# A change to a kernel

A Trainium2 kernel in raw Bass. Each change is traced through the code before it is run; then its result is given, and at the end why.

## The inputs

From the reference program:

~~~python
kernel_name = 'mk_hybrid_d1_jaxref_r8_5a811f'
~~~

The reference program's inputs, by name, type and shape:

~~~text
L0_attn_a_u: float32 [16, 256, 128]
L0_attn_a_w_in: float32 [128, 384]
L0_attn_a_b_in: float32 [384]
L0_attn_a_sf_w: float32 [384, 3]
L0_attn_a_sf_b: float32 [384]
L0_attn_a_f_w1: float32 [3, 64]
L0_attn_a_f_b1: float32 [64]
L0_attn_a_freq1: float32 [64]
L0_attn_a_f_w2: float32 [64, 64]
L0_attn_a_f_b2: float32 [64]
L0_attn_a_freq2: float32 [64]
L0_attn_a_f_w3: float32 [64, 64]
L0_attn_a_f_b3: float32 [64]
L0_attn_a_freq3: float32 [64]
L0_attn_a_f_wout: float32 [64, 128]
L0_attn_a_filt_bias: float32 [128]
L0_attn_a_w_out: float32 [128, 128]
L0_attn_a_b_out: float32 [128]
L0_attn_b_w_attn: float32 [128, 384]
L0_attn_b_w_proj: float32 [128, 128]
L0_ffn_gate_w: float32 [128, 8]
L0_ffn_sh_gate: float32 [128, 256]
L0_ffn_sh_up: float32 [128, 256]
L0_ffn_sh_down: float32 [256, 128]
L0_ffn_rt_gate: float32 [8, 128, 256]
L0_ffn_rt_up: float32 [8, 128, 256]
L0_ffn_rt_down: float32 [8, 256, 128]
~~~

## The kernel

This version passes the check below. Parts that the changes do not touch are left out, as marked.

~~~python
from contextlib import ExitStack
import numpy as np
import concourse.bass as bass
from concourse import mybir
F32 = mybir.dt.float32
BF16 = mybir.dt.bfloat16
I32 = mybir.dt.int32
U32 = mybir.dt.uint32
ALU = mybir.AluOpType
ACT = mybir.ActivationFunctionType
AX = mybir.AxisListType
P = 128
B, L, D = 16, 256, 128
TILES = B * L // P
PAIR = 4
PAIRS = TILES // PAIR
PT = PAIR * P
# ... lines 18 to 23 left out
E = 8
# ... lines 25 to 28 left out
RT = TILES + E - 1
RING = 6
BACK_PARTS = ((1, 7), (1,) * 8)
UP_BANKS = 4
# ... lines 33 to 42 stand in the diff
HC = 32
V_AT = HC - HD
V_N = HEADS * HC + V_AT
# ... lines 46 to 100 left out
def hybrid_block(nc, x, weights, filter_weights, f_w1, filt_bias, b_out, rt_gate, rt_up, rt_down,
                 tables, positions, out):
    with ExitStack() as ctx:
        def sb(name, shape, dt=F32):
            return ctx.enter_context(nc.sbuf_tensor(name, shape, dt))
        def sem(name):
            return ctx.enter_context(nc.semaphore(name))
        bank = [ctx.enter_context(nc.psum_tensor(f"bank{i}", [P, 512], F32)) for i in range(8)]
        sorted_rows = nc.dram_tensor("sorted_rows", [SORTED, D + 1], F32, kind="Internal").ap()
        routed = nc.dram_tensor("routed", [NO_TOKEN + RING * P, D], F32, kind="Internal").ap()
        residual = sb("residual", [P, TILES, D])
# ... lines 112 to 120 left out
        ident = table("identity")
# ... lines 122 to 146 left out
        mean_var = sb("mean_var", [P, TILES, 2])
        rstd = sb("rstd", [P, TILES])
# ... lines 149 to 155 left out
        wide = sb("wide", [P, TILES * D])
# ... lines 157 to 191 left out
        def norm_rstd(pool, ln, k):
# ... lines 193 to 196 left out
            pool.tensor_tensor(step_rstd[:, 0:n], step_rstd[:, 0:n], neg_half[:, 0:n], ALU.pow).then_inc(ln.rstd, 1)
        def norm_apply(dve, ln, k):
            n = ln.n
            dve.wait_ge(ln.rstd, 2 * k + 2)
            wait(dve, ln.turned, k)
            for j in range(n):
                t = bass.ds(k * n + j, 1)
                dve.tensor_scalar(normed[:, j, :], residual[:, t, :], step_stats[:, j, 0:1], step_rstd[:, j:j + 1],
                                  ALU.subtract, ALU.mult).then_inc(ln.normed, 1)
        def keep_stats(dve, m, first, n, added, count):
# ... lines 207 to 209 left out
            for j in range(n):
                dve.bn_stats(stats_kept[:, j, :], residual[:, first + j, :]).then_inc(e_bn, 1)
            dve.wait_ge(e_bn, at + n)
            for j in range(n):
                dve.bn_aggr(mean_var[:, first + j, :], stats_kept[:, j, :]).then_inc(e_aggr, 1)
        def kept_rstd(pool, m, first, n):
            at = m * TILES + first
            here = rstd[:, first:first + n]
            pool.wait_ge(e_aggr, at + n)
# ... lines 219 to 224 stand in the diff
            wait(pe, ln.copied, k)
            for j in range(n):
                turned = pe.transpose(into[:, j * P:(j + 1) * P], normed[:, j, :], ident)
            turned.then_inc(ln.turned, 1)
        ln_c = Norm("conv_ln", PAIR)
# ... lines 230 to 253 left out
        c_conv = sem("c_conv")
        c_value = sem("c_value")
        c_value_turned = sem("c_value_turned")
        c_value_copied = sem("c_value_copied")
        c_forward = sem("c_forward")
        c_prod = sem("c_prod")
        c_spect = sem("c_spect")
        c_inverse = sem("c_inverse")
        c_gated = sem("c_gated")
        c_out = sem("c_out")
        c_bias = sem("c_bias")
        c_added = sem("c_added")
        gates = wide[:]
        r_a = sb("r_a", [P, PAIR, E])
        r_b = sb("r_b", [P, PAIR, E])
        chosen = sb("chosen", [P, 2, PAIR + 1, E])
        chosen_b = sb("chosen_b", [P, 2, PAIR + 1, E], BF16)
        before_b = sb("before_b", [P, P], BF16)
        ones_b = sb("ones_b", [P, P], BF16)
        top = sb("top", [P, 2, PAIR])
        best = sb("best", [P, PAIR])
        half_top = sb("half_top", [P, 2, PAIR])
        score = sb("score", [P, TILES])
        place_f = sb("place_f", [P, PAIR])
        place = sb("place", [P, TILES], I32)
        zeros = sb("zeros", [P, BLANK_N])[:]
# ... lines 280 to 285 left out
        cmp_e = sb("cmp_e", [P, RT, E - 1])
        cmp_step = sb("cmp_step", [P, RT, E - 1])
# ... lines 288 to 290 left out
        tile_expert = sb("tile_expert", [P, RT], I32)
        tile_base = sb("tile_base", [P, RT], I32)
# ... lines 293 to 314 stand in the diff
            return down_banks[m]
        row_in = sb("row_in", [P, RING, D + 1])
        row_token = sb("row_token", [P, RING], I32)
        row_in_t = sb("row_in_t", [P, RING, P])
        row_silu = sb("row_silu", [P, RING, I])
# ... lines 320 to 331 stand in the diff
        e_sent = sem("e_sent")
        e_tiles = sem("e_tiles")
# ... lines 334 to 336 left out
        row_silued, row_acted, row_down = sem("row_silued"), sem("row_acted"), sem("row_down")
        row_weighted, row_tokened, row_copied_out = sem("row_weighted"), sem("row_tokened"), sem("row_copied_out")
# ... lines 339 to 350 stand in the diff
            return (RT * m + n) % RING
        def uses(m, n):
# ... lines 353 to 355 left out
        def pipelined(parts, n_items, ring=1, before=None, first=None):
            leads = [lead for lead, _ in parts]
            for n in range(-max(leads) if first is None else first, n_items - min(min(leads), 0)):
                if before and n in before:
                    before[n]()
                for lead, part in parts:
                    if 0 <= n + lead < n_items:
                        part((n + lead) // ring, (n + lead) % ring)
        def beside(when, ring=1):
            def part(i, r):
                if i * ring + r in when:
                    when[i * ring + r]()
            return part
        def each(part):
            return lambda i, r: part(i)
        AT = 2
# ... lines 372 to 418 left out
        a_added = sem("a_added")
# ... lines 420 to 426 left out
        expert_loads = [(experts_v[:, :, 0:I], rt_gate.rearrange("e p i -> p e i")),
                        (experts_v[:, :, I:2 * I], rt_up.rearrange("e p i -> p e i"))] + [
            (experts_v[:, :, 2 * I + i * D:2 * I + (i + 1) * D],
# ... lines 430 to 436 stand in the diff
                return rows[:, first:first + n, 0:D]
            return scores_odd[:].rearrange("p (t d) -> p t d", t=TILES)[:, first:first + n, :]
# ... lines 439 to 441 left out
        def routed_io(sp, m):
            sp.wait_ge(e_tiles, tabled_to("tile_base", m))
            sp.wait_ge(e_sent, 16 * TILES * (m + 1))
            for n in range(RT):
                r, N = slot(m, n), RT * m + n
                base = sp.value_load(tile_base[0:1, n:n + 1], min_val=0, max_val=SORTED - P)
                wait(sp, row_turned, N - RING + 1)
                wait(sp, row_tokened, N - RING + 1)
                sp.dma_start(row_in[:, r, :], sorted_rows[bass.ds(base, P), :]).then_inc(row_loaded[r], 16)
            for r in range(RING):
                sp.wait_ge(row_stored[r], 16 * slot_uses(m, r))
# ... lines 453 to 456 left out
        def _(sp):
            sp.dma_start(filter_sb[:], filter_weights).then_inc(filter_loaded, 16)
            sp.dma_start(ident, tables[:, 0:P]).then_inc(ident_loaded, 16)
            def load_x(n):
                a, b = x_parts[n:n + 2]
                sp.dma_start(residual[:, a:b, :], x_v[:, a:b, :]).then_inc(x_loaded[n], 16)
            load_x(0)
            load_x(1)
            sp.dma_start(tables_sb[:, at_dft], tables[:, at_dft]).then_inc(dft_loaded, 16)
            sp.dma_start(tables_sb[:, at_inverse], tables[:, at_inverse]).then_inc(inverse_loaded, 16)
            load_x(2)
            for dst, src in expert_loads:
                sp.dma_start(dst, src).then_inc(loaded_experts, 16)
            sp.wait_ge(const_made, CONSTS)
# ... lines 471 to 473 left out
            for k in range(PAIRS):
                sp.wait_ge(e_summed, B + k + 1)
                sp.dma_start(out_v[:, k * PAIR:(k + 1) * PAIR, :], residual[:, k * PAIR:(k + 1) * PAIR, :]
                             ).then_inc(stored, 16)
            sp.wait_ge(stored, 16 * PAIRS)
            sp.wait_ge(sorted_cleared, 16)
            sp.wait_ge(loaded_experts, 16 * len(expert_loads))
            sp.wait_ge(tables_loaded, 16)
        def experts_pool(pool, m):
# ... lines 483 to 489 stand in the diff
                for j in range(PAIR):
                    t = k * PAIR + j
                    pool.wait_ge(e_rows, TILES * m + t + 1)
                    pool.indirect_dma_start(
                        sorted_rows, bass.IndirectOffsetOnAxis(ap=place[:, t:t + 1].bitcast(U32), axis=0),
                        rows[:, t, :], None).then_inc(e_sent, 16)
            def result_rows():
                for n in range(RT):
                    r, N = slot(m, n), RT * m + n
                    pool.wait_ge(row_copied_out, N + 1)
                    pool.wait_ge(row_tokened, N + 1)
                    pool.indirect_dma_start(
                        routed, bass.IndirectOffsetOnAxis(ap=row_token[:, r:r + 1].bitcast(U32), axis=0),
                        row_out[:, r, :], None).then_inc(row_stored[r], 16)
            return pair_rstd, send_rows, result_rows
        @block.gpsimd
        def _(pool):
            pool.memset(held[:, 15:16], 0.0).then_inc(const_made, 1)
            pool.memset(neg_half[:], -0.5).then_inc(const_made, 1)
            pool.memset(zeros, 0.0).then_inc(const_made, 1)
# ... lines 510 to 516 left out
            def norm_rstd_c(k):
                norm_rstd(pool, ln_c, k)
                pool.wait_ge(ln_c.rstd, 2 * k + 2)
                pool.tensor_tensor(step_shift[:], step_stats[:, :, 0], step_rstd[:], ALU.mult).then_inc(c_shift, 1)
                pool.wait_ge(c_shift, 2 * k + 1)
                pool.tensor_tensor(step_shift[:], zeros[:, 0:PAIR], step_shift[:], ALU.subtract).then_inc(c_shift, 1)
            def spectrum_sums(k):
                wait(pool, c_inverse, k)
                pool.wait_ge(c_prod, 4 * k + 2)
                pool.tensor_tensor(spect_y[:, 0, :], prod[:, 0, :], prod[:, 1, :], ALU.subtract).then_inc(c_spect, 1)
                pool.wait_ge(c_prod, 4 * k + 4)
                pool.tensor_tensor(spect_y[:, 1, :], prod[:, 2, :], prod[:, 3, :], ALU.add).then_inc(c_spect, 1)
            def value(k):
                pool.wait_ge(c_conv, 3 * k + 2)
                wait(pool, c_value_turned, k)
                pool.tensor_tensor(value_c[:], conv_xv[:, 0, :], conv_xv[:, 1, :], ALU.mult).then_inc(c_value, 1)
            def out_bias(k):
                if k == 0:
                    pool.wait_ge(weights_loaded, 32)
                pool.wait_ge(ln_c.normed, PAIR * (k + 1))
                here = residual[:, bass.ds(k * PAIR, PAIR), :]
# ... lines 538 to 549 stand in the diff
                norm_rstd(pool, ln_a, 2 * i + r)
            def att_qz(i, r):
                b = 2 * i + r
                pool.wait_ge(a_k_sum, b + 1)
                wait(pool, a_values, b - 1)
                pool.tensor_tensor(qz[:, r, :], qk(b)[:, 0:L], k_sum, ALU.mult).then_inc(a_qz, 1)
            def att_by_head(i, r):
# ... lines 557 to 559 left out
                for j in range(IN_GROUP):
                    pool.tensor_scalar(q_by_head[:, r, j, :], qk(b)[:, 0:L], head_in_group[:, j:j + 1], 1.0,
                                       ALU.mult, ALU.mult).then_inc(a_by_head, 1)
# ... lines 563 to 573 left out
            pair_rstd, send_rows, result_rows = experts_pool(pool, 1)
# ... lines 575 to 579 left out
            def first_send():
                send_rows(0)
            def second_send():
                pair_rstd(6)
                send_rows(1)
# ... lines 585 to 587 left out
            for k in range(2, PAIRS):
                send_rows(k)
            result_rows()
        def mm(pe, out_, lhsT, rhs, start=True, stop=True, **kw):
            return pe.matmul(out_, lhsT, rhs, start=start, stop=stop, **kw)
        def experts_pe(pe, m):
            def turn(k):
                K = PAIRS * m + k
# ... lines 596 to 604 stand in the diff
                pe.wait_ge(e_copied, K + 1)
# ... lines 606 to 612 stand in the diff
                K = PAIRS * m + k
# ... lines 614 to 620 stand in the diff
                    last = mm(pe, rank_bank[m][:, j * E:PE_TILES], ones_b[:], of[:, 0:PE_TILES - j * E], start=False,
                              stop=(j == PAIR - 1), skip_group_check=True)
                if k == PAIRS - 1:
                    for t in range(PAIR + 1):
                        last = mm(pe, rank_bank[m][:, PE_TILES:PE_TILES + E], ones_b[:], of[:, t * E:(t + 1) * E],
                                  start=(t == 0), stop=(t == PAIR), skip_group_check=True)
                last.then_inc(e_ranked, 1)
            def up_half(k, b):
# ... lines 629 to 642 stand in the diff
                        last = mm(pe, down_bank(m, k)[:, j * P:(j + 1) * P], act_sh[:, K % 2, b, j * P:(j + 1) * P],
                                  shared_down[:, b, :], start=(b == 0 and j == 0), stop=(b == IB - 1),
                                  skip_group_check=True)
                last.then_inc(e_down, 1)
            def up(k):
                up_half(k, 0)
                up_half(k, 1)
# ... lines 650 to 676 left out
            def row_turn(n):
# ... lines 678 to 680 left out
                pe.transpose(row_turn_banks[m][n % 2][:, 0:P], row_in[:, r, 0:D], ident).then_inc(row_turned, 1)
            def row_up_(n):
# ... lines 683 to 686 left out
                if n == UP_BANKS - 1:
                    pe.wait_ge(e_added, PAIRS * m + LATER)
                for b in range(2 * IB):
                    last = mm(pe, row_up_banks[m][n % UP_BANKS][:, b * P:(b + 1) * P],
                              row_weights[:, N % WEIGHT_BUFS, b * P:(b + 1) * P], row_in_t[:, r, :])
                last.then_inc(row_up, 1)
            def row_down_(n):
                r, N = slot(m, n), RT * m + n
                expert = pe.value_load(tile_expert[0:1, n:n + 1], min_val=0, max_val=E - 1)
# ... lines 696 to 702 stand in the diff
            def row_tiles():
                pe.wait_ge(e_tiles, tabled_to("tile_expert", m))
                pipelined([(3, each(row_turn)), (2, each(row_up_)), (0, each(row_down_))], RT)
                pe.wait_ge(row_acted, RT * (m + 1))
                up(LATER)
                down(LATER)
                pe.wait_ge(row_copied_out, RT * (m + 1))
# ... lines 710 to 713 left out
        def _(pe):
# ... lines 715 to 748 left out
            def project(k):
# ... lines 750 to 755 left out
            def turn_value(k):
# ... lines 757 to 761 left out
            def forward(k):
# ... lines 763 to 772 left out
            def inverse(k):
# ... lines 774 to 786 left out
            def project_out(k):
                pe.wait_ge(c_gated, k + 1)
                wait(pe, c_added, k)
# ... lines 790 to 794 left out
            def conv_turn(k):
                wait(pe, c_value_copied, k - 1)
                if k == 0:
                    pe.wait_ge(ident_loaded, 16)
                norm_turn(pe, ln_c, k, bank[0])
            def tables_there():
                pe.wait_ge(const_made, CONSTS)
                pe.wait_ge(tables_loaded, 16)
            turn, gate, rank, up_half, pairs, row_tiles = experts_pe(pe, 0)
            def first_turn():
# ... lines 805 to 817 stand in the diff
            conv_turn(0)
            filter_out()
            project(0)
            spectrum_of_bias()
            for t in range(TAU):
# ... lines 823 to 838 stand in the diff
            def att_turn(i, r):
                wait(pe, a_v, 2 * i + r)
                norm_turn(pe, ln_a, 2 * i + r, bank[0])
            def att_project(i, r):
# ... lines 843 to 846 left out
                mm(pe, bank[1][:, L:2 * L], w_attn_sb[:, D:2 * D], normed_t[:, 0:L]).then_inc(a_proj, 1)
# ... lines 848 to 919 left out
            turn, gate, rank, up_half, pairs, row_tiles = experts_pe(pe, 1)
            def first_turn():
                turn(0)
            def first_gate():
# ... lines 924 to 928 left out
            def second_gate():
                gate(1)
                turn(2)
            def first_shared():
                up_half(0, 0)
                rank(1)
            def third_gate():
                gate(2)
                turn(3)
            def third_rank():
                rank(2)
            pipelined([(2, att_scores(0)), (0, beside({15: third_gate}, 2)), (0, att_out),
# ... lines 941 to 944 left out
                           (2, att_state), (2, att_den), (0, beside({13: first_turn}, 2))], B, 2)
            up_half(0, 1)
            pairs()
            row_tiles()
        def copy(act, out_, in_):
            return act.activation(out_, in_, ACT.Copy)
        def experts_act(act, m):
# ... lines 952 to 958 stand in the diff
                act.activation(half_top[:, K % 2, :], top[:, K % 2, :], ACT.Tanh, scale=0.5).then_inc(e_score, 1)
                act.wait_ge(e_score, 2 * K + 1)
                act.activation(score[:, k * PAIR:(k + 1) * PAIR], half_top[:, K % 2, :], ACT.Identity,
                               bias=held[:, 13:14], scale=0.5).then_inc(e_score, 1)
                act.wait_ge(e_score, 2 * K + 2)
                for j in range(PAIR):
                    t = k * PAIR + j
                    act.activation(rows[:, t, 0:D], normed_of[k % NORMED_BUFS][:, j, :], ACT.Identity,
                                   bias=held[:, 15:16], scale=score[:, t:t + 1]).then_inc(e_rows, 1)
            def silu_half(k, b):
                K = PAIRS * m + k
                act.wait_ge(e_up, IB * K + b + 1)
                wait(act, e_act, IB * (K - 1) + b + 1)
                act.activation(silu_sh[:, b, :], silu_bank(m, k, b)[:], ACT.Silu).then_inc(e_silu, 1)
# ... lines 973 to 975 left out
            def silu_table():
                act.wait_ge(const_made, CONSTS)
                act.activation(held[:, 14:15], held[:, 15:16], ACT.Silu)
# ... lines 979 to 997 left out
            def row_copy(n):
# ... lines 999 to 1001 left out
                copy(act, row_in_t[:, r, :], row_turn_banks[m][n % 2][:, 0:P]).then_inc(row_copied, 1)
            def row_silu_(n):
# ... lines 1004 to 1006 left out
                act.activation(row_silu[:, r, :], row_up_banks[m][n % UP_BANKS][:, 0:I], ACT.Silu).then_inc(row_silued, 1)
            def row_result(n):
# ... lines 1009 to 1015 stand in the diff
                    shared_silu(k)
            return silu_table, keep, scale_rows, silu_half, pairs, row_tiles
        @block.scalar
        def _(act):
# ... lines 1020 to 1030 left out
            def filter_sine(n):
                act.wait_ge(flt, FLT_LAYER * (n + 1) + 1)
                act.activation(filter_h[:], filter_r[:], ACT.Sin, scale=-TWO_PI_BELOW).then_inc(flt_act, 1)
            def copy_spectrum():
# ... lines 1035 to 1039 left out
            def copy_normed(k):
# ... lines 1041 to 1043 left out
            def conv_apply(k):
                act.wait_ge(c_shift, 2 * k + 2)
                wait(act, ln_c.turned, k)
                for j in range(PAIR):
                    act.activation(normed[:, j, :], residual[:, bass.ds(k * PAIR + j, 1), :].rearrange("p a d -> p (a d)"),
                                   ACT.Identity, bias=step_shift[:, j:j + 1], scale=step_rstd[:, j:j + 1]
                                   ).then_inc(ln_c.normed, 1)
            def copy_value(k):
                act.wait_ge(c_value_turned, k + 1)
                wait(act, c_forward, 2 * k)
                copy(act, value_t[:].rearrange("p j d -> p (j d)"), bank[0][:]).then_inc(c_value_copied, 1)
            def tap2(k):
                if k == 0:
                    act.wait_ge(edges_made, EDGE_STEPS)
                for n, g in enumerate(THIRDS):
                    act.wait_ge(c_proj, 3 * k + n + 1)
                    if g:
                        wait(act, c_value, k)
                        dst = conv_xv[:, g - 1, :]
                    else:
                        dst = gates[:, bass.ds(k * PT, PT)]
# ... lines 1065 to 1080 stand in the diff
            filter_sine(2)
            copy_normed(0)
# ... lines 1083 to 1091 stand in the diff
                b = 2 * i + r
                act.wait_ge(ln_a.turned, b + 1)
                wait(act, a_vproj, b)
                copy(act, normed_t[:, 0:L], bank[0][:, 0:L]).then_inc(ln_a.copied, 1)
            def att_apply(i, r):
                b = 2 * i + r
                act.wait_ge(a_shift, b + 1)
                wait(act, ln_a.turned, b)
                for j in range(AT):
                    act.activation(normed[:, j, :], residual[:, b * AT + j, :], ACT.Identity,
                                   bias=step_shift[:, j:j + 1], scale=step_rstd[:, j:j + 1]).then_inc(ln_a.normed, 1)
# ... lines 1103 to 1142 left out
            silu_table, keep, scale_rows, silu_half, pairs, row_tiles = experts_act(act, 1)
# ... lines 1144 to 1161 left out
        def experts_dve(dve, m):
            def bc(ap, axis, n):
                v = ap.unsqueeze(axis)
                shape = list(v.shape)
                shape[axis] = n
                return v.to_broadcast(shape)
# ... lines 1168 to 1173 stand in the diff
                for j in range(PAIR):
                    t = k * PAIR + j
                    dve.tensor_scalar(normed_of[k % NORMED_BUFS][:, j, :], residual[:, t, :], mean_var[:, t, 0:1],
                                      rstd[:, t:t + 1], ALU.subtract, ALU.mult).then_inc(e_normed, 1)
# ... lines 1178 to 1183 stand in the diff
                logits = logits_bank[m][:, 0:PE_TILES].rearrange("p (t e) -> p t e", e=E)
                if k == 0:
                    dve.tensor_copy(chosen[:, now, 0, :], region_share).then_inc(e_seeded, 1)
                    dve.wait_ge(e_seeded, m + 1)
                dve.wait_ge(e_logits, K + 1)
                wait(dve, e_score, 2 * (K - 1))
                routed_step("top", k, dve.tensor_reduce(top[:, now, :], logits, AX.X, ALU.max))
                routed_step("is_top", k, dve.tensor_tensor(r_a[:], logits, bc(top[:, now, :], 2, E), ALU.is_equal))
                routed_step("ranked_top", k, dve.tensor_tensor(r_b[:], r_a[:], bc(tie_rank, 1, PAIR), ALU.mult))
                routed_step("best", k, dve.tensor_reduce(best[:], r_b[:], AX.X, ALU.max))
                routed_step("chosen", k, dve.tensor_tensor(chosen[:, now, 1:PAIR + 1, :], r_b[:], bc(best[:], 2, E),
                                                           ALU.is_equal))
                wait(dve, e_ranked, K - 1)
                routed_step("chosen_b", k, dve.tensor_copy(chosen_b[:, now, :, :], chosen[:, now, :, :]))
                dve.tensor_reduce(chosen[:, then, 0, :], chosen[:, now, :, :].rearrange("p t e -> p e t"), AX.X,
                                  ALU.add).then_inc(e_route, 1)
            def find_place(k):
# ... lines 1201 to 1209 stand in the diff
            def tile_experts():
                steps = E - 1
                tabled_step("n_tok", dve.tensor_tensor(n_tok[:], rank_bank[m][:, PE_TILES:PE_TILES + E], region_start,
                                                       ALU.subtract))
                tabled_step("tiles_x", dve.tensor_scalar(n_tiles[:], n_tok[:], (P - 1) / 2, 1.0 / P, ALU.add, ALU.mult))
                tabled_step("tiles_round", dve.tensor_scalar(n_tiles[:], n_tiles[:], ROUND, None, ALU.add))
# ... lines 1216 to 1244 left out
            def gate_up(k, b):
                K = PAIRS * m + k
                dve.wait_ge(e_silu, IB * K + b + 1)
                wait(dve, e_down, K - 1)
                dve.tensor_tensor(act_sh[:, K % 2, b, :], silu_sh[:, b, :], up_bank(m, k, b)[:], ALU.mult
                                  ).then_inc(e_act, 1)
            def add_shared(k):
                dve.wait_ge(e_down, PAIRS * m + k + 1)
                here = residual[:, k * PAIR:(k + 1) * PAIR, :]
# ... lines 1254 to 1318 left out
        def add_routed(dve, m, first, n):
            part = part_of(m, first // PAIR)
            dve.wait_ge(e_back[m][part], 16 * BACK_PARTS[m][part])
            here = residual[:, first:first + n, :]
# ... lines 1323 to 1325 left out
        def _(dve):
# ... lines 1327 to 1369 left out
            def first_frequency():
# ... lines 1371 to 1374 left out
            def short_conv(k):
# ... lines 1376 to 1390 left out
            def products(k):
                wait(dve, c_spect, 2 * k)
                for n, (c, part) in enumerate(((0, 0), (1, 1), (1, 2), (0, 1))):
                    dve.wait_ge(c_forward, 2 * k + c + 1)
                    dve.tensor_tensor(
                        prod[:, n, :].rearrange("p (f b d) -> p f b d", f=FB, b=2),
                        bank[4 + c][:].rearrange("p (f b d) -> p f b d", f=FB, b=2),
                        spectrum[:, part, :, :].unsqueeze(2).to_broadcast([P, FB, 2, D]), ALU.mult).then_inc(c_prod, 1)
            def gate(k):
                dve.wait_ge(c_inverse, k + 1)
                wait(dve, c_out, k)
                dve.tensor_tensor(gated[:], bank[6][:], gates[:, bass.ds(k * PT, PT)], ALU.mult).then_inc(c_gated, 1)
            def add_conv(k):
                dve.wait_ge(c_out, k + 1)
                dve.wait_ge(c_bias, k + 1)
                here = residual[:, bass.ds(k * PAIR, PAIR), :]
                dve.tensor_tensor(here, here, bank[7][:].rearrange("p (j d) -> p j d", j=PAIR), ALU.add
                                  ).then_inc(c_added, 1)
            def conv_stats(k):
                keep_stats(dve, 0, k * PAIR, PAIR, c_added, k + 1)
            def conv_stats_in(k):
                dve.wait_ge(x_loaded[min(k, 2)], 16)
                norm_stats(dve, ln_c, k)
            def tables_there():
                dve.wait_ge(tables_loaded, 16)
# ... lines 1416 to 1432 stand in the diff
            filter_layer(1)
            short_conv_edges()
            filter_layer(2)
# ... lines 1436 to 1451 stand in the diff
            def att_in(i, r):
                b = 2 * i + r
                add_routed(dve, 0, b * AT, AT)
                norm_stats(dve, ln_a, b, e_summed)
            def att_shift(i, r):
                b = 2 * i + r
                dve.wait_ge(ln_a.rstd, 2 * b + 2)
                dve.scalar_tensor_tensor(step_shift[:, 0:AT], step_stats[:, 0:AT, 0], -1.0, step_rstd[:, 0:AT],
                                         ALU.mult, ALU.mult).then_inc(a_shift, 1)
            def att_feature_sum(i, r):
# ... lines 1462 to 1464 left out
                dve.scalar_tensor_tensor(qk(b), att_exp, 1.0, att_relu, ALU.min, ALU.add).then_inc(a_qk, 1)
            def att_k_sum(i, r):
# ... lines 1467 to 1469 left out
                dve.tensor_tensor_scan(k_sum, qk(b)[:, L:2 * L], zeros[:, 0:L], 0.0, ALU.add, ALU.add).then_inc(a_k_sum, 1)
# ... lines 1471 to 1500 left out
            def att_add(i, r):
                b = 2 * i + r
                dve.wait_ge(a_out, b + 1)
                here = residual[:, bass.ds(b * AT, AT), :]
# ... lines 1505 to 1513 left out
            apply_kept, choose, find_place, gate_up, add_shared, pairs, row_tiles = experts_dve(dve, 1)
            def first_applies():
                dve.wait_ge(ln_a.turned, B)
                apply_kept(0)
                apply_kept(1)
            def first_choice():
                choose(0)
                apply_kept(2)
            def first_place():
                find_place(0)
            def second_choice():
                choose(1)
            def second_place():
                find_place(1)
                apply_kept(3)
            def third_choice():
                choose(2)
# ... lines 1531 to 1586 left out
~~~

## The check

Each version is built for the chip and then run in the instruction-level simulator with its race detector on. The run must end, and the outputs must be finite and agree with the reference within bounds. A version can fail by a data race, a semaphore race, a deadlock, NaN or inf, wrong values, a read of memory that it has not written, or a refusal by the build. The simulator fills memory that was never written with NaN and refuses most reads of bytes that still belong to an earlier tile.

## Change 1, to the kernel above

~~~diff
--- before.py
+++ after.py
@@ -33,10 +33,12 @@
 WEIGHT_BUFS = 3
 REGION = TILES * P
 SORTED = -(-((E - 1) * REGION + RT * P) // (8 * P)) * 8 * P
-BLANK_N = 2 * (D + 1)
+BLANK_ROWS = 8
+BLANK_N = BLANK_ROWS * (D + 1)
 PE_TILES = PAIR * E
 NORMED_BUFS = 3
 LATER = PAIRS - 2
+EARLY = 3
 HEADS, HD = 16, 8
 GROUPS = 4
 IN_GROUP = HEADS // GROUPS
@@ -219,6 +221,13 @@
             pool.tensor_tensor(here, mean_var[:, first:first + n, 1], eps_tile[:, 0:n], ALU.add).then_inc(e_eps, n)
             pool.wait_ge(e_eps, at + n)
             pool.tensor_tensor(here, here, neg_half[:, 0:n], ALU.pow).then_inc(e_rstd, n)
+        def kept_shift(pool, k):
+            here = early_shift[:, k * PAIR:(k + 1) * PAIR]
+            pool.wait_ge(e_rstd, PAIR * (k + 1))
+            pool.tensor_tensor(here, mean_var[:, k * PAIR:(k + 1) * PAIR, 0], rstd[:, k * PAIR:(k + 1) * PAIR], ALU.mult
+                               ).then_inc(e_shift, 1)
+            pool.wait_ge(e_shift, 2 * k + 1)
+            pool.tensor_tensor(here, zeros[:, 0:PAIR], here, ALU.subtract).then_inc(e_shift, 1)
         def norm_turn(pe, ln, k, into):
             n = ln.n
             pe.wait_ge(ln.normed, n * (k + 1))
@@ -293,22 +302,23 @@
         silu_sh = sb("silu_sh", [P, IB, PT])
         act_sh = prod[:].rearrange("p (r i) t -> p r i t", r=2)
         normed_of = (normed, *(conv_xv[:, c, :].rearrange("p (j d) -> p j d", j=PAIR) for c in range(2)))
-        turn_bank = bank[0]
+        turn_banks = (bank[1], bank[0])
         logits_bank = (bank[2], bank[1])
         rank_bank = (bank[3], bank[4])
         silu_banks = ((bank[4], bank[6]), (bank[5], bank[7]))
-        up_banks = ((bank[5], bank[7]), (bank[6], bank[3]))
-        down_banks = (bank[1], bank[2])
-        row_turn_banks = ((bank[0], bank[2]), (bank[0], bank[1]))
-        row_up_banks = ((bank[3], bank[4], bank[5], bank[1]), (bank[4], bank[5], bank[3], bank[2]))
+        up_banks = ((bank[5], bank[0]), (bank[6], bank[3]))
+        down_banks = (bank[7], bank[2])
+        row_turn_banks = ((bank[1], bank[2]), (bank[0], bank[1]))
+        row_up_banks = ((bank[3], bank[4], bank[0], bank[7]), (bank[4], bank[5], bank[3], bank[2]))
+        row_down_banks = ((bank[5], bank[6]), (bank[6], bank[7]))
         def later(first, second, k, b):
             return (first if k == LATER else second)[b]
         def silu_bank(m, k, b):
-            r = row_up_banks[m]
-            return later((r[3], r[0]), (r[2], bank[6]), k, b) if k >= LATER else silu_banks[m][b]
+            r, d = row_up_banks[m], row_down_banks[m]
+            return later((r[3], r[0]), (r[2], d[0]), k, b) if k >= LATER else silu_banks[m][b]
         def up_bank(m, k, b):
-            t, r = row_turn_banks[m], row_up_banks[m]
-            return later((t[0], r[1]), (bank[7], r[3]), k, b) if k >= LATER else up_banks[m][b]
+            t, r, d = row_turn_banks[m], row_up_banks[m], row_down_banks[m]
+            return later((t[0], r[1]), (d[1], r[3]), k, b) if k >= LATER else up_banks[m][b]
         def down_bank(m, k):
             if k >= LATER:
                 return row_turn_banks[m][1] if k == LATER else row_up_banks[m][0]
@@ -320,12 +330,16 @@
         row_act = sb("row_act", [P, RING, I])
         row_weights = sb("row_weights", [P, WEIGHT_BUFS, 2 * I])
         row_out = sb("row_out", [P, RING, D])
-        normed_all = wide[:]
+        def normed_at(m, k):
+            return wide[:, k * PT:(k + 1) * PT]
+        early_shift = sb("early_shift", [P, EARLY * PAIR])
+        e_shift = sem("e_shift")
         e_bn, e_aggr, e_eps, e_rstd = sem("e_bn"), sem("e_aggr"), sem("e_eps"), sem("e_rstd")
         e_normed, e_turned, e_copied = sem("e_normed"), sem("e_turned"), sem("e_copied")
         e_logits = sem("e_logits")
         e_seeded = sem("e_seeded")
         e_route = sem("e_route")
+        e_placed = sem("e_placed")
         e_ranked = sem("e_ranked")
         e_score = sem("e_score")
         e_rows = sem("e_rows")
@@ -339,12 +353,15 @@
         row_stored = [sem(f"row_stored{r}") for r in range(RING)]
         e_back = [[sem(f"e_back{m}_{n}") for n in range(len(parts))] for m, parts in enumerate(BACK_PARTS)]
         e_summed = sem("e_summed")
-        ROUTE = ("top", "is_top", "ranked_top", "best", "chosen", "chosen_b", "so_far", "place_of", "place_f", "place")
+        ROUTE = ("top", "is_top", "ranked_top", "best", "chosen", "chosen_b", "so_far")
+        PLACED = ("place_of", "place_f", "place")
         TILE_TABLE = ("n_tok", "tiles_x", "tiles_round", "n_tiles", "tile_ends", "past", "expert_f", "tile_expert",
                       "base_step", "base_of", "base_f", "base", "tile_base",
                       "left_step", "left_tiles", "left_of", "left_f", "left", "blank_at", "dump")
         def routed_to(step, m, k):
             return len(ROUTE) * (PAIRS * m + k) + ROUTE.index(step) + 1
+        def placed_to(step, m, k):
+            return len(PLACED) * (PAIRS * m + k) + PLACED.index(step) + 1
         def tabled_to(step, m):
             return len(TILE_TABLE) * m + TILE_TABLE.index(step) + 1
         def slot(m, n):
@@ -430,7 +447,7 @@
              rt_down[:, i * P:(i + 1) * P, :].rearrange("e p d -> p e d")) for i in range(IB)]
         def clear_sorted(sp):
             flat = sorted_rows.rearrange("r d -> (r d)").rearrange("(p n c) -> p n c", p=P, c=BLANK_N)
-            sp.dma_start(flat, zeros.unsqueeze(1).to_broadcast([P, SORTED // (2 * P), BLANK_N])
+            sp.dma_start(flat, zeros.unsqueeze(1).to_broadcast([P, SORTED // (BLANK_ROWS * P), BLANK_N])
                          ).then_inc(sorted_cleared, 16)
         def results(m, first, n):
             if m == 0:
@@ -483,7 +500,7 @@
             def pair_rstd(k):
                 kept_rstd(pool, m, k * PAIR, PAIR)
             def send_rows(k):
-                pool.wait_ge(e_route, routed_to("place", m, k))
+                pool.wait_ge(e_placed, placed_to("place", m, k))
                 if k == 0 and m == 0:
                     pool.wait_ge(sorted_cleared, 16)
                     pool.wait_ge(tokens_numbered, 1)
@@ -538,12 +555,17 @@
                 pool.tensor_tensor(here, here, b_out_all[:].rearrange("p (a d) -> p a d", a=1).to_broadcast(
                     [P, PAIR, D]), ALU.add).then_inc(c_bias, 1)
             pair_rstd, send_rows, result_rows = experts_pool(pool, 0)
+            def early_shifts(k):
+                if k < EARLY:
+                    kept_shift(pool, k)
             def first_send():
                 send_rows(0)
+            def second_send():
+                send_rows(1)
             pipelined([(3, each(norm_rstd_c)), (2, each(out_bias)), (2, each(value)),
-                             (1, each(spectrum_sums)), (-1, each(pair_rstd)),
-                             (0, beside({7: first_send}))], PAIRS)
-            for k in range(1, PAIRS):
+                       (1, each(spectrum_sums)), (-1, each(pair_rstd)), (-1, each(early_shifts)),
+                       (0, beside({6: first_send, 7: second_send}))], PAIRS)
+            for k in range(2, PAIRS):
                 send_rows(k)
             result_rows()
             def att_rstd(i, r):
@@ -596,9 +618,9 @@
                 pe.wait_ge(e_normed, PAIR * (K + 1))
                 wait(pe, e_copied, K)
                 if k == 0 and m == 0:
-                    pe.wait_ge(c_value_copied, PAIRS)
+                    pe.wait_ge(c_conv, 3 * PAIRS)
                 for j in range(PAIR):
-                    last = pe.transpose(turn_bank[:, j * P:(j + 1) * P], normed_of[k % NORMED_BUFS][:, j, :], ident)
+                    last = pe.transpose(turn_banks[m][:, j * P:(j + 1) * P], normed_of[k % NORMED_BUFS][:, j, :], ident)
                 last.then_inc(e_turned, 1)
             def gate(k):
                 K = PAIRS * m + k
@@ -606,7 +628,7 @@
                 if K:
                     pe.wait_ge(e_route, len(ROUTE) * (K - 1) + ROUTE.index("is_top") + 1)
                 for j in range(PAIR):
-                    last = mm(pe, logits_bank[m][:, j * E:(j + 1) * E], normed_all[:, k * PT + j * P:k * PT + (j + 1) * P],
+                    last = mm(pe, logits_bank[m][:, j * E:(j + 1) * E], normed_at(m, k)[:, j * P:(j + 1) * P],
                               gate_sb)
                 last.then_inc(e_logits, 1)
             def rank(k):
@@ -614,7 +636,7 @@
                 of = chosen_b[:, K % 2, :, :].rearrange("p t e -> p (t e)")
                 pe.wait_ge(e_route, routed_to("chosen_b", m, k))
                 if K:
-                    pe.wait_ge(e_route, len(ROUTE) * (K - 1) + ROUTE.index("place_of") + 1)
+                    pe.wait_ge(e_placed, len(PLACED) * (K - 1) + PLACED.index("place_of") + 1)
                 wait(pe, e_tiles, len(TILE_TABLE) * m)
                 mm(pe, rank_bank[m][:, 0:PE_TILES], before_b[:], of[:, E:E + PE_TILES], stop=False, skip_group_check=True)
                 for j in range(PAIR):
@@ -629,14 +651,18 @@
                 K = PAIRS * m + k
                 pe.wait_ge(e_copied, K + 1)
                 wait(pe, e_act, IB * (K - 1) + b + 1)
-                if k == 0 and b == 1:
-                    pe.wait_ge(*((c_added, PAIRS) if m == 0 else (a_added, B)))
-                here = normed_all[:, k * PT:(k + 1) * PT]
+                if k == 0 and m == 0:
+                    pe.wait_ge(*((c_prod, 4 * PAIRS) if b == 0 else (c_gated, PAIRS)))
+                if k == 0 and m == 1 and b == 1:
+                    pe.wait_ge(a_added, B)
+                here = normed_at(m, k)
                 mm(pe, silu_bank(m, k, b)[:], shared_gate[:, b * P:(b + 1) * P], here)
                 mm(pe, up_bank(m, k, b)[:], shared_up[:, b * P:(b + 1) * P], here).then_inc(e_up, 1)
             def down(k):
                 K = PAIRS * m + k
                 wait(pe, e_added, K)
+                if k == 0 and m == 0:
+                    pe.wait_ge(c_added, PAIRS)
                 for b in range(IB):
                     pe.wait_ge(e_act, IB * K + b + 1)
                     for j in range(PAIR):
@@ -696,7 +722,7 @@
                 pe.wait_ge(row_acted, N + 1)
                 wait(pe, row_copied_out, N - 1)
                 for b in range(IB):
-                    last = mm(pe, bank[6 + n % 2][:, 0:D], row_act[:, r, b * P:(b + 1) * P],
+                    last = mm(pe, row_down_banks[m][n % 2][:, 0:D], row_act[:, r, b * P:(b + 1) * P],
                               experts[:, bass.ds(expert * WE + 2 * I + b * D, D)],
                               start=(b == 0), stop=(b == IB - 1))
                 last.then_inc(row_down, 1)
@@ -805,13 +831,19 @@
                 turn(0)
             def first_gate():
                 gate(0)
+            def second_gate():
+                gate(2)
+            def second_turn():
                 turn(1)
-            def beside_last_gating():
                 rank(0)
+            def first_shared():
+                rank(1)
+                up_half(0, 0)
+                turn(3)
+            def third_gate():
                 gate(1)
+            def third_turn():
                 turn(2)
-                pe.wait_ge(c_prod, 4 * PAIRS)
-                up_half(0, 0)
             filter_first()
             filter_layer(1, f_w2_sb)
             filter_layer(2, f_w3_sb)
@@ -823,16 +855,13 @@
                 spectrum_of(t)
                 if t == 1:
                     conv_turn(1)
-            pipelined([(1, each(turn_value)), (2, each(project)), (0, each(inverse)),
-                           (0, beside({7: beside_last_gating})), (1, each(forward)),
-                           (3, each(conv_turn)), (0, beside({6: first_turn})), (0, each(project_out)),
-                           (0, beside({6: first_gate}))], PAIRS, 1,
+            pipelined([(0, beside({6: first_turn})), (1, each(turn_value)), (2, each(project)),
+                       (0, beside({6: first_gate, 7: second_gate})), (0, each(inverse)),
+                       (0, beside({6: second_turn, 7: first_shared})), (1, each(forward)), (0, beside({6: third_gate})),
+                       (3, each(conv_turn)), (0, each(project_out)), (0, beside({6: third_turn}))], PAIRS, 1,
                       {6: tables_there}, first=-1)
-            rank(1)
-            gate(2)
-            turn(3)
+            rank(2)
             up_half(0, 1)
-            rank(2)
             pe.wait_ge(loaded_experts, 16 * len(expert_loads))
             pairs()
             row_tiles()
@@ -952,7 +981,7 @@
             def keep(k):
                 K = PAIRS * m + k
                 act.wait_ge(e_turned, K + 1)
-                copy(act, normed_all[:, k * PT:(k + 1) * PT], turn_bank[:]).then_inc(e_copied, 1)
+                copy(act, normed_at(m, k), turn_banks[m][:]).then_inc(e_copied, 1)
             def scale_rows(k):
                 K = PAIRS * m + k
                 act.wait_ge(e_route, routed_to("top", m, k))
@@ -1009,7 +1038,7 @@
                 r, N = slot(m, n), RT * m + n
                 act.wait_ge(row_down, N + 1)
                 wait(act, row_stored[r], 16 * uses(m, n))
-                copy(act, row_out[:, r, :], bank[6 + n % 2][:, 0:D]).then_inc(row_copied_out, 1)
+                copy(act, row_out[:, r, :], row_down_banks[m][n % 2][:, 0:D]).then_inc(row_copied_out, 1)
             def row_tiles():
                 pipelined([(3, each(row_copy)), (2, each(row_silu_)), (0, each(row_result))], RT)
                 for k in range(LATER, PAIRS):
@@ -1065,16 +1094,31 @@
                     act.activation(dst, bank[1 + g][:], ACT.Identity, bias=conv_bias[:, g:g + 1],
                                    scale=taps[:, g, 2:3]).then_inc(c_tap2, 1)
             silu_table, keep, scale_rows, silu_half, pairs, row_tiles = experts_act(act, 0)
-            def first_keeps():
+            def early_apply(k):
+                act.wait_ge(e_shift, 2 * k + 2)
+                if k == 0:
+                    act.wait_ge(ln_c.turned, PAIRS)
+                else:
+                    act.wait_ge(c_value, PAIRS)
+                for j in range(PAIR):
+                    t = k * PAIR + j
+                    act.activation(normed_of[k][:, j, :], residual[:, t, :], ACT.Identity,
+                                   bias=early_shift[:, t:t + 1], scale=rstd[:, t:t + 1]).then_inc(e_normed, 1)
+            def first_apply():
+                early_apply(0)
+            def second_apply():
+                early_apply(1)
                 keep(0)
+            def third_apply():
+                silu_table()
+                scale_rows(0)
                 keep(1)
+                early_apply(2)
             def first_silu():
+                scale_rows(1)
                 keep(2)
-                scale_rows(0)
                 silu_half(0, 0)
                 keep(3)
-                silu_half(0, 1)
-                scale_rows(1)
             filter_sine(0)
             filter_sine(1)
             conv_apply(0)
@@ -1083,9 +1127,10 @@
             tap2(0)
             conv_apply(1)
             copy_normed(1)
-            pipelined([(1, each(copy_value)), (1, beside({0: copy_spectrum})), (2, each(tap2)), (3, each(conv_apply)),
-                       (3, each(copy_normed)), (0, beside({6: first_keeps, 7: first_silu}))], PAIRS, 1,
-                      {6: silu_table}, first=-1)
+            pipelined([(0, beside({6: second_apply})), (1, each(copy_value)), (1, beside({0: copy_spectrum})),
+                       (2, each(tap2)), (3, each(conv_apply)), (3, each(copy_normed)),
+                       (0, beside({5: first_apply, 6: third_apply, 7: first_silu}))], PAIRS, 1, first=-1)
+            silu_half(0, 1)
             pairs()
             row_tiles()
             def att_normed(i, r):
@@ -1168,6 +1213,8 @@
             def apply_kept(k):
                 K = PAIRS * m + k
                 dve.wait_ge(e_rstd, PAIR * (K + 1))
+                if m == 0 and k == EARLY:
+                    dve.wait_ge(e_normed, PAIR * EARLY)
                 if k >= NORMED_BUFS:
                     dve.wait_ge(e_turned, K - NORMED_BUFS + 1)
                     dve.wait_ge(e_rows, PAIR * (K - NORMED_BUFS + 1))
@@ -1178,6 +1225,9 @@
             def routed_step(step, k, ins):
                 ins.then_inc(e_route, 1)
                 dve.wait_ge(e_route, routed_to(step, m, k))
+            def placed_step(step, k, ins):
+                ins.then_inc(e_placed, 1)
+                dve.wait_ge(e_placed, placed_to(step, m, k))
             def choose(k):
                 K = PAIRS * m + k
                 now, then = K % 2, (K + 1) % 2
@@ -1201,9 +1251,9 @@
                 K = PAIRS * m + k
                 dve.wait_ge(e_ranked, K + 1)
                 rank = rank_bank[m][:, 0:PE_TILES].rearrange("p (t e) -> p t e", e=E)
-                routed_step("place_of", k, dve.tensor_tensor(r_a[:], rank, chosen[:, K % 2, 1:PAIR + 1, :], ALU.mult))
-                routed_step("place_f", k, dve.tensor_reduce(place_f[:], r_a[:], AX.X, ALU.add))
-                routed_step("place", k, dve.tensor_copy(place[:, k * PAIR:(k + 1) * PAIR], place_f[:]))
+                placed_step("place_of", k, dve.tensor_tensor(r_a[:], rank, chosen[:, K % 2, 1:PAIR + 1, :], ALU.mult))
+                placed_step("place_f", k, dve.tensor_reduce(place_f[:], r_a[:], AX.X, ALU.add))
+                placed_step("place", k, dve.tensor_copy(place[:, k * PAIR:(k + 1) * PAIR], place_f[:]))
             def tabled_step(step, ins):
                 ins.then_inc(e_tiles, 1)
                 dve.wait_ge(e_tiles, tabled_to(step, m))
@@ -1416,17 +1466,18 @@
                 dve.wait_ge(const_made, CONSTS)
                 dve.tensor_copy(rows[:, :, D], table("token_numbers")).then_inc(tokens_numbered, 1)
             apply_kept, choose, find_place, gate_up, add_shared, pairs, row_tiles = experts_dve(dve, 0)
-            def first_applies():
-                apply_kept(0)
-                apply_kept(1)
             def first_choice():
                 choose(0)
-            def third_apply():
-                apply_kept(2)
+            def first_place():
+                find_place(0)
             def second_choice():
-                find_place(0)
                 choose(1)
+            def third_choice():
+                choose(2)
                 apply_kept(3)
+            def second_place():
+                find_place(1)
+                gate_up(0, 0)
             filter_turns_step()
             filter_layer(0)
             conv_stats_in(0)
@@ -1436,16 +1487,11 @@
             conv_stats_in(1)
             filter_decay()
             short_conv(0)
-            pipelined([(3, each(conv_stats_in)), (2, each(short_conv)), (0, each(gate)),
-                            (0, beside({6: first_applies, 7: second_choice})), (1, beside({0: first_frequency})),
-                            (1, each(products)),
-                            (0, beside({6: first_choice})), (0, each(add_conv)), (0, each(conv_stats)),
-                            (0, beside({6: third_apply}))], PAIRS, 1,
-                      {6: tables_there}, first=-1)
-            find_place(1)
-            choose(2)
+            pipelined([(3, each(conv_stats_in)), (2, each(short_conv)), (0, beside({6: first_choice, 7: third_choice})),
+                       (0, each(gate)), (0, beside({6: first_place, 7: second_place})),
+                       (1, beside({0: first_frequency})), (1, each(products)), (0, beside({6: second_choice})),
+                       (0, each(add_conv)), (0, each(conv_stats))], PAIRS, 1, {6: tables_there}, first=-1)
             apply_kept(4)
-            gate_up(0, 0)
             find_place(2)
             pairs()
             row_tiles()
~~~

### Trace

1. The hunks in order.
- Constants: `BLANK_N` 258 → 1032, `EARLY = 3`.
- `kept_shift` is new: Pool writes `early_shift`, incrementing `e_shift`.
- Banks for m=0: turn 0→1, up (5,7)→(5,0), down 1→7, row turn (1,2), row up (3,4,0,7), row down (5,6). m=1 keeps its banks.
- `normed_at` replaces `normed_all`.
- `e_placed` and `PLACED` are split out of `ROUTE`, now 7 steps.
- `clear_sorted` count changes; `send_rows` waits on `e_placed`.
- Pool adds early shifts and an earlier first and second send.
- PE `turn`, `rank`, `up_half`, `down`: new waits; PE, ACT and DVE pipelines are reordered.
- ACT does the applies of pairs 0..2; DVE starts at pair 3 after `e_normed` 12.

2. Clearing. REGION = 4096, RT = 39, so 28672 + 4992 = 33664, rounded up to 1024s: SORTED = 33792. Each partition holds 33792·129/128 = 34056 floats, and 34056/1032 = 33 = SORTED // 1024. Source and destination agree. `zeros` grows by 3096 bytes and `early_shift` takes 48 bytes; the total cannot be formed. The slices `zeros[:, 0:PAIR]` and `[:, 0:L]` still fit.

3. Shifts. For k=0 Pool waits `e_rstd` 4, multiplies, waits `e_shift` 1, subtracts, reaching 2. k=2 ends at 6. ACT waits `2 * k + 2` = 2, 4, 6. Only Pool increments this semaphore. Bias and scale are [P,1] SBUF columns, legal for ACTIVATE.

4. Does `e_normed` become ambiguous with two incrementers? ACT supplies 4, 8, 12. DVE's first increment lies behind `dve.wait_ge(e_normed, PAIR * EARLY)` = 12, so thresholds 4, 8, 12 belong to ACT alone and 16 needs both in order. That wait also orders ACT's reads of residual pairs 0..2 before `add_shared` rewrites them.

5. Early applies and aliases. `early_apply(0)` writes `normed` at ACT n=5 after `ln_c.turned` 8; the last conv transpose has read it. `early_apply(1)` and `(2)` write `conv_xv` 0 and 1 after `c_value` 8, which is Pool's last read; Pool reaches `value(7)` at n=5. Residual data arrive through `c_added` → stats → `e_aggr` → `e_rstd` → `e_shift`.

6. `keep(k)` overwrites `wide` columns of pair k, which are `gates` of pair k. Can DVE's `gate(k)` still be reading? `e_turned` K+1 needs `e_normed`, which needs the pair's rstd, which needs its `c_added`, after `c_out` and `c_gated`. For `keep(3)`, `e_rstd` 16 does the same. `gate(7)` reads pair 7 only.

7. n=6, by queue.
- PE: turn 0, turn_value 7, gate 0, inverse 6, turn 1, rank 0, forward 7, gate 1, project_out 6, turn 2.
- ACT: early_apply 1, keep 0, copy_value 7, silu_table, scale_rows 0, keep 1, early_apply 2.
- DVE: choose 0, gate 6, find_place 0, products 7, choose 1, add_conv 6, conv_stats 6.
- Pool: spectrum_sums 7, pair_rstd 5, send 0.

turn 0 needs `e_normed` 4 (ACT n=5) and `c_conv` 24 (DVE n=5). keep 0 follows, then gate 0, then choose 0. rank 0 follows inverse 6, whose inputs are from n=5; find_place 0 follows. forward 7 needs copy_value 7, ahead of scale_rows 0 on ACT. gate 1 needs keep 1, behind scale_rows 0, whose `top` is given by choose 0. choose 1 needs gate 1 and products 7, both available. turn 2 needs early_apply 2. send 0 needs place 0 and `e_rows` 4. No cycle.

8. n=7.
- PE: gate 2, inverse 7, rank 1, up_half(0,0), turn 3, project_out 7.
- ACT: scale_rows 1, keep 2, silu(0,0), keep 3.
- DVE: choose 2, apply_kept 3, gate 7, find_place 1, gate_up(0,0), add_conv 7, conv_stats 7.
- Pool: pair_rstd 6, send 1.

gate 2 needs keep 2 (turn 2 done) and `e_route` 7+2 = 9, from choose 1. choose 2 needs `e_logits` 3, `e_score` 2 and `e_ranked` 1. apply_kept 3 needs `e_rows` 4. inverse 7 needs `c_spect` 16 from Pool n=6. rank 1 needs `e_placed` 1, find_place 1 follows it. silu(0,0) follows up_half(0,0); gate_up(0,0) follows; turn 3 needs `e_normed` 16, issued before gate 7. Closed without a cycle. Pool's pair_rstd 7 comes at n=8 and nothing it waits on lies behind it.

9. The tail: PE rank 2 waits `e_placed` 3+1 = 4, met by find_place 1 before add_conv 7. up_half(0,1) waits `c_gated` 8. DVE then does apply_kept 4 (`e_turned` 2, `e_rows` 8) and find_place 2. The items completed before `pairs()` are those of the old order on every engine, so the omitted bodies start from the same state.

10. PSUM. Bank 1 for turn 0: `c_conv` 24 closes the project reads, and banks 2 and 3 with it. Banks 4 and 5 for up_half(0,0): `c_prod` 32 ends the products. Bank 6 for up_half(0,1): `c_gated` 8. Bank 0 there: its last reader is copy_value 7; gate_up is no help, but early_apply 2 is issued after that copy on ACT's FIFO, and PE has waited for its `e_normed` 12. Bank 7 for down: the new `c_added` 8.

11. `act_sh` aliases `prod`. gate_up(0,0) writes `prod` row 0; Pool's last read is spectrum_sums 7. DVE has waited `c_inverse` 8 in `gate(7)`, and inverse 7 consumes `c_spect` 16.

12. Row banks of m=0. The row phase is the old assignment renamed 0→1, 1→7, 5→0, 7→6, 6→5. Entering from pairs: row-up n=3 uses bank 7, the down bank, guarded by the `e_added` wait at `UP_BANKS - 1`. Bank 0 (up, b=1) and banks 5, 6 are read before `e_act` of pair 5, which `down(5)` waits for. `pairs` is left out, so its placement of that down is not visible. Leftover pairs: pair 6 uses 7,3 / 1,4 / 2 after `row_acted`; pair 7 uses 0,5 / 6,7 / 3, with 5 and 6 freed by `row_copied_out`. Attention's bank 0 is reached through DVE's `add_routed`, later on that queue than gate_up(7,0), which waits for the silu that reads bank 0.

13. Choosing ahead of placing: choose 2 writes `chosen[:, 0, 1:]` after find_place 0, and `chosen[:, 1, 0]`; find_place 1 reads `chosen[:, 1, 1:]`. Disjoint. `so_far` of K=1 reaches 14, and the wait for `top` at 15 covers it. The final `so_far` of m=0 precedes find_place 7, whose completed steps come later in DVE's strict FIFO. `r_a` users are separated by step waits.

14. Does writing `rows` at ACT n=6 clobber conv data? `dve.tensor_copy(rows[:, :, D], ...)` already touches every tile of it at DVE n=6, before products 7, so it is not live conv memory there. silu_table still precedes scale_rows, so its `const_made` wait covers `held`.

15. The riskiest new access is the write of bank 0 by up_half(0,1) on the former value/turn bank, closed by `e_normed` 12 after copy_value 7 on ACT. The split of `e_normed` closes at the wait for 12. No fault is found; residual doubt is SBUF space and the omitted `pairs` bodies. A pass is forecast.

Verdict before the run: it passes the check (chance of passing: 85 in 100).

### Result

The version passed the check. It also gave the right result on a Trainium2 chip.

## Why change 1 passed

A near version deadlocked:

~~~text
DeadlockException: Deadlock detected!
simulate(): machine quiescent with 21 timeline(s) still parked — deadlock:
  core 0 I-10225: parked on SemWait { wait: SyncWait { sync_type: semaphore, id: 153, ant_name: Some("e_route"), wait_mode: sem_ge_imm, wait_value: Some(21), wait_reg: None }, receive_overhead_ns: 7 }
  core 0 I-1567: parked on SemWait { wait: SyncWait { sync_type: semaphore, id: 153, ant_name: Some("e_route"), wait_mode: sem_ge_imm, wait_value: Some(20), wait_reg: None }, receive_overhead_ns: 8 }
[cut]
~~~

From that version to this one:

~~~diff
--- before.py
+++ after.py
@@ -340,4 +340,5 @@
         e_seeded = sem("e_seeded")
         e_route = sem("e_route")
+        e_placed = sem("e_placed")
         e_ranked = sem("e_ranked")
         e_score = sem("e_score")
@@ -353,5 +354,6 @@
         e_back = [[sem(f"e_back{m}_{n}") for n in range(len(parts))] for m, parts in enumerate(BACK_PARTS)]
         e_summed = sem("e_summed")
-        ROUTE = ("top", "is_top", "ranked_top", "best", "chosen", "chosen_b", "so_far", "place_of", "place_f", "place")
+        ROUTE = ("top", "is_top", "ranked_top", "best", "chosen", "chosen_b", "so_far")
+        PLACED = ("place_of", "place_f", "place")
         TILE_TABLE = ("n_tok", "tiles_x", "tiles_round", "n_tiles", "tile_ends", "past", "expert_f", "tile_expert",
                       "base_step", "base_of", "base_f", "base", "tile_base",
@@ -359,4 +361,6 @@
         def routed_to(step, m, k):
             return len(ROUTE) * (PAIRS * m + k) + ROUTE.index(step) + 1
+        def placed_to(step, m, k):
+            return len(PLACED) * (PAIRS * m + k) + PLACED.index(step) + 1
         def tabled_to(step, m):
             return len(TILE_TABLE) * m + TILE_TABLE.index(step) + 1
@@ -497,5 +501,5 @@
                 kept_rstd(pool, m, k * PAIR, PAIR)
             def send_rows(k):
-                pool.wait_ge(e_route, routed_to("place", m, k))
+                pool.wait_ge(e_placed, placed_to("place", m, k))
                 if k == 0 and m == 0:
                     pool.wait_ge(sorted_cleared, 16)
@@ -633,5 +637,5 @@
                 pe.wait_ge(e_route, routed_to("chosen_b", m, k))
                 if K:
-                    pe.wait_ge(e_route, len(ROUTE) * (K - 1) + ROUTE.index("place_of") + 1)
+                    pe.wait_ge(e_placed, len(PLACED) * (K - 1) + PLACED.index("place_of") + 1)
                 wait(pe, e_tiles, len(TILE_TABLE) * m)
                 mm(pe, rank_bank[m][:, 0:PE_TILES], before_b[:], of[:, E:E + PE_TILES], stop=False, skip_group_check=True)
@@ -1222,4 +1226,7 @@
                 ins.then_inc(e_route, 1)
                 dve.wait_ge(e_route, routed_to(step, m, k))
+            def placed_step(step, k, ins):
+                ins.then_inc(e_placed, 1)
+                dve.wait_ge(e_placed, placed_to(step, m, k))
             def choose(k):
                 K = PAIRS * m + k
@@ -1245,7 +1252,7 @@
                 dve.wait_ge(e_ranked, K + 1)
                 rank = rank_bank[m][:, 0:PE_TILES].rearrange("p (t e) -> p t e", e=E)
-                routed_step("place_of", k, dve.tensor_tensor(r_a[:], rank, chosen[:, K % 2, 1:PAIR + 1, :], ALU.mult))
-                routed_step("place_f", k, dve.tensor_reduce(place_f[:], r_a[:], AX.X, ALU.add))
-                routed_step("place", k, dve.tensor_copy(place[:, k * PAIR:(k + 1) * PAIR], place_f[:]))
+                placed_step("place_of", k, dve.tensor_tensor(r_a[:], rank, chosen[:, K % 2, 1:PAIR + 1, :], ALU.mult))
+                placed_step("place_f", k, dve.tensor_reduce(place_f[:], r_a[:], AX.X, ALU.add))
+                placed_step("place", k, dve.tensor_copy(place[:, k * PAIR:(k + 1) * PAIR], place_f[:]))
             def tabled_step(step, ins):
                 ins.then_inc(e_tiles, 1)
~~~

The change moves `choose(2)` ahead of `find_place(1)` on the DVE queue. Every step except `so_far` waits for a count computed from its place in a fixed list, so each semaphore must be incremented in that list's order.

The near version kept all ten steps on `e_route`:
- `choose(0)` brings it to 7, `find_place(0)` to 10 and `choose(1)` to 17.
- The "top" step of `choose(2)` brings it to 18, but `routed_to("top", 0, 2)` is 21.
- The three missing increments are those of `find_place(1)`, queued behind that wait on the same engine.

The message shows `e_route` wait 21, which matches this step. It also shows wait 20, which equals `routed_to("place", 0, 1)`, the wait in Pool's `send_rows(1)`. The message names no engine, so both attributions are likely rather than certain.

In this version `ROUTE` has seven steps, and `PLACED` counts on `e_placed`. Two `choose` calls give 14, and "top" of `choose(2)` makes 15, exactly `routed_to("top", 0, 2)`. `find_place(1)` takes `e_placed` from 3 to 6, whatever `choose` has done. `rank` and `send_rows` wait on `e_placed` as well. The deciding rule comes from the code: a queue's wait on a count that only it increments must not exceed what that queue has issued by then, and, where each step adds 1, must equal it to cover the step just issued.

The trace in hindsight. The forecast was right. One sentence of step 9 is false as written: the items completed before `pairs()` are not the old ones on every engine, because the applies of pairs 0..2 moved from DVE to ACT, as step 1 says; only the set over PE, ACT and DVE is the same. Steps 8, 9 and 13 decided it: they recount `e_route` 9 for `gate(2)`, `e_placed` 4 for `rank(2)`, and "top" at 15 after 14. The trace never says that the split is what permits `choose(2)` before `find_place(1)`, and step 15 ranks the bank 0 write as riskiest instead, so the main risk is closed by numbers but not named. Steps 9 and 12 rest partly on the left-out `pairs`. Step 14 rests on a guess: the storage behind `rows` is not printed, and a copy into its column D does not show that the other columns are free. The result settles the SBUF space doubt. For the `pairs` and `rows` doubts it shows no failure in the simulator and a right result on the chip.

To carry over. When a reorder lets one stage of item k+1 run before a later stage of item k on the same queue, recompute every cumulative wait whose semaphore both stages increment. One cure is to give each order-changing stage its own count, with all waiting engines moved to it.
